# Double-buffered row-sum accumulator in the second operand buffer, and later waits for the constants

A Trainium2 kernel in raw Bass, reviewed for correctness before it was run.

## The reference

~~~python
import numpy as np
import jax
import jax.numpy as jnp
def _softmax(x, axis=-1):
    return jax.nn.softmax(x, axis=axis)
def _gelu(x):
    return jax.nn.gelu(x, approximate=True)
def _silu(x):
    return jax.nn.silu(x)
def _sigmoid(x):
    return jax.nn.sigmoid(x)
def _layernorm(x, axis=-1, eps=1e-05):
    m = jnp.mean(x, axis=axis, keepdims=True)
    v = jnp.var(x, axis=axis, keepdims=True)
    return (x - m) / jnp.sqrt(v + eps)
def _scatter_add(tgt, idx, src, axis=0):
    return tgt.at[idx].add(src)
def _segment_sum(src, seg, n):
    return jax.ops.segment_sum(src, seg, n)
kernel_name = 'mk_adj_resnorm_d4_adj_r2_156093'
def setup_inputs(seed: int=0):
    np.random.seed(seed)
    _w = jnp.asarray
    def _rec_inputs():
        import jax
        import jax.numpy as jnp
        _gk = jax.random.key(seed)
        x = -9.806e-05 + 1 * jax.random.normal(jax.random.fold_in(_gk, 1), (4096, 128), jnp.float32)
        _a = jax.random.bernoulli(jax.random.fold_in(_gk, 2), 0.000488281, (4096, 4096))
        _a = jnp.logical_or(_a, jnp.eye(4096, dtype=bool))
        _af = _a.astype(jnp.float32)
        _af = _af * jax.random.uniform(jax.random.fold_in(_gk, 3), (4096, 4096), jnp.float32, 0.05, 1)
        adj = _af
        return (x, adj)
    x, adj = _rec_inputs()
    def _L0_gnn_setup():
        import jax, jax.numpy as jnp
        import numpy as np
        def _lap_mul(A, x):
            d = 1.0 / jnp.sqrt(jnp.sum(A, axis=-1))
            return d[:, None] * (A @ (d[:, None] * x))
        key = jax.random.key(seed)
        k1, k2, k3, k4, k5, k6 = jax.random.split(key, 6)
        N, D_IN, D_OUT = (2048, 128, 128)
        x = jax.random.normal(k1, (N, D_IN), dtype=jnp.float32)
        A = jax.random.uniform(k2, (N, N), dtype=jnp.float32)
        s1 = 1.0 / np.sqrt(D_IN)
        W1 = jax.random.uniform(k3, (D_IN, D_OUT), minval=-s1, maxval=s1, dtype=jnp.float32)
        b1 = jax.random.uniform(k4, (D_OUT,), minval=-s1, maxval=s1, dtype=jnp.float32)
        W2 = jax.random.uniform(k5, (D_IN, D_OUT), minval=-s1, maxval=s1, dtype=jnp.float32)
        b2 = jax.random.uniform(k6, (D_OUT,), minval=-s1, maxval=s1, dtype=jnp.float32)
        return {'x': x, 'A': A, 'W1': W1, 'b1': b1, 'W2': W2, 'b2': b2, 'sigma': 1, 'k': 4}
    _L0_gnn_all = _L0_gnn_setup()
    _L0_gnn_in = {k: v for k, v in _L0_gnn_all.items() if k in ('W1', 'b1', 'W2', 'b2')}
    del _L0_gnn_all
    def _L1_gnn_setup():
        import jax, jax.numpy as jnp
        import numpy as np
        N = 4096
        D = 128
        key = jax.random.key(seed)
        kx, ka, kw1, kw2 = jax.random.split(key, 4)
        x = jax.random.normal(kx, (N, D), dtype=jnp.float32)
        A = jax.random.uniform(ka, (N, N), dtype=jnp.float32)
        s = 0.05
        W1 = jax.random.normal(kw1, (D, D), dtype=jnp.float32) * s
        b1 = jnp.zeros((D,), dtype=jnp.float32)
        W2 = jax.random.normal(kw2, (D, D), dtype=jnp.float32) * s
        b2 = jnp.zeros((D,), dtype=jnp.float32)
        return {'x': x, 'A': A, 'W1': W1, 'b1': b1, 'W2': W2, 'b2': b2}
    _L1_gnn_all = _L1_gnn_setup()
    _L1_gnn_in = {k: v for k, v in _L1_gnn_all.items() if k in ('W1', 'b1', 'W2', 'b2')}
    del _L1_gnn_all
    def _L2_gnn_setup():
        import jax, jax.numpy as jnp
        import numpy as np
        EPS = 1e-05
        MIN_NORM = 1e-15
        def _norm(x):
            return jnp.maximum(jnp.linalg.norm(x, axis=-1, keepdims=True), MIN_NORM)
        def _artanh(x):
            return jnp.arctanh(jnp.clip(x, -1.0 + EPS, 1.0 - EPS))
        def expmap0(u):
            un = _norm(u)
            return jnp.tanh(un) * u / un
        def logmap0(y):
            yn = _norm(y)
            return _artanh(yn) * y / yn
        def mobius_matvec(W, x):
            mx = x @ W
            xn = _norm(x)
            mxn = _norm(mx)
            res = jnp.tanh(mxn / xn * _artanh(xn)) * mx / mxn
            zero = jnp.all(mx == 0.0, axis=-1, keepdims=True)
            return jnp.where(zero, 0.0, res)
        def mobius_scalar_mul(r, x):
            xn = _norm(x)
            return jnp.tanh(r * _artanh(xn)) * x / xn
        def _clamp_abs(x, eps=1e-10):
            return jnp.where(x >= 0.0, jnp.maximum(x, eps), jnp.minimum(x, -eps))
        key = jax.random.key(seed)
        k1, k2, k3 = jax.random.split(key, 3)
        N, D_IN, D_OUT = (4096, 128, 128)
        AVG_DEG = 64.0
        v = 0.1 * jax.random.normal(k1, (N, D_IN), dtype=jnp.float32)
        X = expmap0(v)
        mask = (jax.random.uniform(k2, (N, N)) < AVG_DEG / N).astype(jnp.float32)
        mask = mask + jnp.eye(N, dtype=jnp.float32)
        A_hat = mask / mask.sum(-1, keepdims=True)
        W = jax.random.uniform(k3, (D_IN, D_OUT), dtype=jnp.float32)
        return {'X': X, 'A_hat': A_hat, 'W': W}
    _L2_gnn_all = _L2_gnn_setup()
    _L2_gnn_in = {k: v for k, v in _L2_gnn_all.items() if k in ('W',)}
    del _L2_gnn_all
    def _L3_gnn_setup():
        import jax, jax.numpy as jnp
        import numpy as np
        EPS = 1e-06
        key = jax.random.key(seed)
        k1, k2, k3 = jax.random.split(key, 3)
        N, F_IN, F_OUT = (4096, 128, 128)
        x = jax.random.normal(k1, (N, F_IN), dtype=jnp.float32)
        adj = jax.random.uniform(k2, (N, N), dtype=jnp.float32)
        stdv = 1.0 / np.sqrt(F_OUT)
        weight = jax.random.uniform(k3, (F_IN, F_OUT), dtype=jnp.float32, minval=-stdv, maxval=stdv)
        return {'x': x, 'adj': adj, 'weight': weight}
    _L3_gnn_all = _L3_gnn_setup()
    _L3_gnn_in = {k: v for k, v in _L3_gnn_all.items() if k in ('weight',)}
    del _L3_gnn_all
    return {'x': x, 'adj': adj, 'L0_gnn_W1': _L0_gnn_in['W1'], 'L0_gnn_b1': _L0_gnn_in['b1'], 'L0_gnn_W2': _L0_gnn_in['W2'], 'L0_gnn_b2': _L0_gnn_in['b2'], 'L1_gnn_W1': _L1_gnn_in['W1'], 'L1_gnn_b1': _L1_gnn_in['b1'], 'L1_gnn_W2': _L1_gnn_in['W2'], 'L1_gnn_b2': _L1_gnn_in['b2'], 'L2_gnn_W': _L2_gnn_in['W'], 'L3_gnn_weight': _L3_gnn_in['weight']}
def reference(x, adj, L0_gnn_W1, L0_gnn_b1, L0_gnn_W2, L0_gnn_b2, L1_gnn_W1, L1_gnn_b1, L1_gnn_W2, L1_gnn_b2, L2_gnn_W, L3_gnn_weight):
    import jax
    import jax.numpy as jnp
    def _L0_gnn_ref(x, A, W1, b1, W2, b2, sigma, k):
        import jax, jax.numpy as jnp
        import numpy as np
        def _lap_mul(A, x):
            d = 1.0 / jnp.sqrt(jnp.sum(A, axis=-1))
            return d[:, None] * (A @ (d[:, None] * x))
        z = _lap_mul(A, x) @ W1 + b1
        z = jax.nn.leaky_relu(z, negative_slope=0.1)
        sq = jnp.sum(z * z, axis=-1)
        d2 = sq[:, None] + sq[None, :] - 2.0 * (z @ z.T)
        d2 = jnp.maximum(d2, 0.0)
        S = jnp.sqrt(d2 + 1e-10)
        S = jnp.exp(-S / (2.0 * sigma))
        order = jnp.argsort(-S, axis=-1)
        ranks = jnp.argsort(order, axis=-1)
        S = jnp.where(ranks < k, S, 0.0)
        A2 = S + A
        out = _lap_mul(A2, x) @ W2 + b2
        return out
    def _L1_gnn_ref(x, A, W1, b1, W2, b2):
        import jax, jax.numpy as jnp
        import numpy as np
        N = 4096
        D = 128
        h = jax.nn.relu(jnp.matmul(A, jnp.matmul(x, W1)) + b1)
        h = jax.nn.relu(jnp.matmul(A, jnp.matmul(h, W2)) + b2)
        return h
    def _L2_gnn_ref(X, A_hat, W):
        import jax, jax.numpy as jnp
        import numpy as np
        EPS = 1e-05
        MIN_NORM = 1e-15
        def _norm(x):
            return jnp.maximum(jnp.linalg.norm(x, axis=-1, keepdims=True), MIN_NORM)
        def _artanh(x):
            return jnp.arctanh(jnp.clip(x, -1.0 + EPS, 1.0 - EPS))
        def expmap0(u):
            un = _norm(u)
            return jnp.tanh(un) * u / un
        def logmap0(y):
            yn = _norm(y)
            return _artanh(yn) * y / yn
        def mobius_matvec(W, x):
            mx = x @ W
            xn = _norm(x)
            mxn = _norm(mx)
            res = jnp.tanh(mxn / xn * _artanh(xn)) * mx / mxn
            zero = jnp.all(mx == 0.0, axis=-1, keepdims=True)
            return jnp.where(zero, 0.0, res)
        def mobius_scalar_mul(r, x):
            xn = _norm(x)
            return jnp.tanh(r * _artanh(xn)) * x / xn
        def _clamp_abs(x, eps=1e-10):
            return jnp.where(x >= 0.0, jnp.maximum(x, eps), jnp.minimum(x, -eps))
        XW = mobius_matvec(W, X)
        sq = jnp.sum(XW * XW, axis=-1, keepdims=True)
        gamma = 2.0 / jnp.maximum(1.0 - sq, EPS)
        nominator = A_hat @ (gamma * XW)
        denominator = _clamp_abs(A_hat @ (gamma - 1.0))
        two_mean = nominator / denominator
        m = mobius_scalar_mul(0.5, two_mean)
        r = A_hat.sum(-1, keepdims=True)
        AXW = mobius_scalar_mul(r, m)
        return expmap0(jax.nn.relu(logmap0(AXW)))
    def _L3_gnn_ref(x, adj, weight):
        import jax, jax.numpy as jnp
        import numpy as np
        EPS = 1e-06
        N = adj.shape[0]
        a_tilde = adj + jnp.eye(N, dtype=adj.dtype)
        d_inv_sqrt = jax.lax.rsqrt(jnp.sum(adj, axis=1) + EPS)
        adj_norm = d_inv_sqrt[:, None] * a_tilde * d_inv_sqrt[None, :]
        support = x @ weight
        return adj_norm @ support
    x = _layernorm(x + _L0_gnn_ref(x, adj, L0_gnn_W1, L0_gnn_b1, L0_gnn_W2, L0_gnn_b2, 1, 4), axis=-1)
    x = _layernorm(x + _L1_gnn_ref(x, adj, L1_gnn_W1, L1_gnn_b1, L1_gnn_W2, L1_gnn_b2), axis=-1)
    x = _layernorm(x + _L2_gnn_ref(x, adj, L2_gnn_W), axis=-1)
    x = _layernorm(x + _L3_gnn_ref(x, adj, L3_gnn_weight), axis=-1)
    return x
_drawn_inputs = setup_inputs
def setup_inputs(seed=0):
    import zlib
    import numpy as np
    out = dict(_drawn_inputs(seed))
    spreads = {'L1_gnn_b1': (0.0, 0.1), 'L1_gnn_b2': (0.0, 0.1)}
    factors = {}
    for name, (base, spread) in spreads.items():
        noise = np.random.default_rng([zlib.crc32(name.encode()), seed]).standard_normal(out[name].shape)
        drawn = base * np.exp(spread * noise) if base else spread * noise
        out[name] = jnp.asarray(drawn.astype(out[name].dtype))
    for name, factor in factors.items():
        out[name] = (out[name] * factor).astype(out[name].dtype)
    return out
~~~

## The kernel before

This version passed the check below.

Parts that the change does not touch are left out, as marked.

~~~python
import math
import numpy as np
import concourse.bass as bass
from concourse import mybir
from concourse.alu_op_type import AluOpType as ALU
from contextlib import ExitStack
F32 = mybir.dt.float32
F32R = mybir.dt.float32r
U32 = mybir.dt.uint32
ACT = mybir.ActivationFunctionType
AX = mybir.AxisListType
N, D, P = 4096, 128, 128
PANELS = 4
PW = N // PANELS
KT = PW // P
PIECES = 16
JT = N // P // PIECES
BANK = 512
CH = PW // BANK
RAW = 8
HI = 4
LN_EPS, L3_EPS, TOP = 1e-5, 1e-6, 4
CLIP, MIN_NORM, TINY = float(np.float32(1.0 - 1e-5)), 1e-15, 1e-10
ARTANH_CLIP = 0.5 * math.log((1.0 + CLIP) / (1.0 - CLIP))
SUMS, SMOOTH, KNN, GCN1, GCN2, HYPER, NORMED = range(7)
BUF = {SMOOTH: 0, KNN: 0, GCN1: 1, GCN2: 0, HYPER: 1, NORMED: 0}
ZBUF = 1
PER_X = PIECES // PANELS
EARLY = [(p * PIECES + t, p, (t + PER_X * p) % PIECES) for p in range(1, PANELS)
         for t in range(PIECES - PER_X * p, PIECES)]
LATE = ([(2, q) for q in range(8, 12)] + [(1, q) for q in range(4, 8)] + [(3, q) for q in range(12, 16)]
        + [(2, q) for q in range(12, 16)] + [(1, q) for q in range(8, 16)] + [(0, q) for q in range(16)])
SUMMED = PANELS * PIECES
SMOOTHED = EARLY + [(SUMMED + i, p, q) for i, (p, q) in enumerate(LATE)]
DONE_AT = {p: len(LATE) - 1 - [a for a, _ in LATE][::-1].index(p) for p in range(PANELS)}
assert sorted((p, q) for _, p, q in SMOOTHED) == [(p, q) for p in range(PANELS) for q in range(PIECES)]
assert len(LATE) % RAW == 0 and len(EARLY) % HI == 0
LATE_ENDS = [[(SUMS, 3, i)] if i < 8 else [] for i in range(12)] + [[(SMOOTH, 3, 2 * i), (SMOOTH, 3, 2 * i + 1)] for i in range(8)]\
    + [[(SMOOTH, 2, 2 * i), (SMOOTH, 2, 2 * i + 1)] for i in range(8)] + [[(SMOOTH, 1, i)] for i in range(12)]
assert len(LATE_ENDS) == len(LATE)
POOL_FIRST = [n % 4 != 3 if n < SUMMED else n % 4 == 3 for n, _, _ in SMOOTHED]
POOL_Q = {KNN: (), GCN1: (3, 7, 11, 15), GCN2: (3, 7, 11, 15),
          HYPER: (0, 2, 4, 6, 8, 10, 12, 14), NORMED: (3, 7, 11, 15)}
G_PE = (4, 6, 7, 9, 11, 12, 13)
G_DVE = tuple(q for q in range(PIECES) if q not in G_PE)
STREAMED = range(SMOOTH, NORMED + 1)
NEAR = -1
def build(nc, at, x, w01, b01, w02, b02, w11, b11, w12, b12, w2, w3, out):
    x_dram = {SUMS: x, NEAR: x, KNN: x, GCN2: nc.dram_tensor("x_after_0", [PANELS, P, KT * D], F32).ap(),
              HYPER: nc.dram_tensor("x_after_1", [PANELS, P, KT * D], F32).ap(),
              NORMED: nc.dram_tensor("x_after_2", [PANELS, P, KT * D], F32).ap()}
    scaled_rows = nc.dram_tensor("scaled_rows", [N, D], F32).ap()
    ctx = ExitStack()
    with ctx:
        def sem(name):
            return ctx.enter_context(nc.semaphore(name))
        arena_bytes = 211968
        ctx.enter_context(nc.sbuf_tensor("arena", [P, arena_bytes // 4], F32))
        base = nc.sbuf_base - arena_bytes
        top = [base]
        def at_byte(name, shape, dtype, offset):
            return nc.alloc_sbuf_tensor_at(name, [P, *shape], dtype, offset=offset)
        def place(name, shape, dtype):
            size = 4
            for s in shape:
                size *= s
            offset = top[0]
            top[0] += (size + 31) // 32 * 32
            assert top[0] <= base + arena_bytes, name
            return at_byte(name, shape, dtype, offset), offset
        raw, raw_at = place("raw", [RAW, JT, PW], F32)
        low = at_byte("low", [RAW, JT, PW], F32R, raw_at)
        high, high_at = place("high", [HI, JT, PW], F32R)
        scores = [at_byte(f"scores{i}", [N], F32, high_at + i * 4 * N) for i in range(2)]
        xh = [place(f"xh{i}", [N // P, D], F32R)[0] for i in range(2)]
        xl = [place(f"xl{i}", [N // P, D], F32R)[0] for i in range(2)]
        zh = xh[ZBUF][:, :, :].rearrange("p t d -> p (t d)")
        zl = xl[ZBUF][:, :, :].rearrange("p t d -> p (t d)")
        d_bc, d_at = place("d_bc", [N], F32)
        h_rows = at_byte("h_rows", [N], F32R, d_at)
        gathered = at_byte("gathered", [KT, TOP, D], F32, d_at)
        g_sum = at_byte("g_sum", [PW], F32, d_at)
        g_whole = at_byte("g_whole", [PW], F32, d_at + 4 * PW)
        t0, t0_at = place("t0", [PW], F32)
        t1, _ = place("t1", [PW], F32)
        t2, _ = place("t2", [PW], F32)
        a_sum = at_byte("a_sum", [JT, PW], F32, t0_at)
        xr, _ = place("xr", [PW], F32)
        w_names = ("w01", "w02", "w11", "w12", "w2", "w3")
        w = {n: place(n + "_sb", [D], F32)[0] for n in w_names}
        b02_bc, _ = place("b02_bc", [D], F32)
        b_cols, _ = place("b_cols", [3], F32)
        ident, _ = place("ident", [P], F32)
        ones, _ = place("ones", [P], F32)
        neg_half, _ = place("neg_half", [P], F32)
        ones_r, _ = place("ones_r", [P], F32R)
        z_tile_h = [place(f"z_tile_h{i}", [P], F32R)[0] for i in range(2)]
        z_tile_l = [place(f"z_tile_l{i}", [P], F32R)[0] for i in range(2)]
        top_v, _ = place("top_v", [KT, 8], F32)
        top_i, _ = place("top_i", [KT, 8], U32)
        near_i, _ = place("near_i", [N // P, TOP], U32)
        near_s, _ = place("near_s", [N // P, TOP], F32)
        ids, _ = place("ids", [KT, TOP], U32)
        dist, _ = place("dist", [KT, TOP], F32)
        a_rows, _ = place("a_rows", [N // P], F32)
        d_col, _ = place("d_col", [N // P], F32)
        s_col, _ = place("s_col", [N // P], F32)
        d2_col, _ = place("d2_col", [N // P], F32)
# ... lines 109 to 115 left out
        ps = ctx.enter_context(nc.psum_tensor("ps", [P, 8 * BANK], F32))
        E0, E1 = 4 * BANK, 6 * BANK
        e0, e1 = ps[:, E0:E0 + PW], ps[:, E1:E1 + PW]
        def acc(p, lo=0, n=PW, s=None):
            if s == SMOOTH and p == 3:
                return ps[:, E0 + lo:E0 + lo + n]
            return ps[:, bass.ds(p % 2 * PW + lo, n)]
        def part(t, p, n=PW):
            return t[:, bass.ds(p * n, n)]
        def rows(t):
# ... lines 126 to 140 left out
        S = {}
# ... lines 142 to 153 left out
        class Chain:
            def __init__(self, eng, name, per):
                self.eng, self.sem, self.per = eng, flag(name), per
            def begin(self, p):
                self.p, self.k = p, 0
            def link(self, *ins, apart=False):
                for i in ins:
                    self.k += 1
# ... lines 162 to 174 left out
        def slot_use(s, p, q):
            return 16 * (2 * (4 * (s - KNN) + p) + q // RAW + (SUMMED + len(LATE)) // RAW + 1)
        def low_count(s, p, q):
            mine = q in POOL_Q[s]
# ... lines 179 to 187 left out
        XR_USERS = (SUMS, NEAR, KNN, GCN2, HYPER, NORMED)
# ... lines 189 to 192 left out
        def _(sp):
            sp.sem_inc(raw_free, RAW)
            in_turn = [(p, (t + PER_X * p) % PIECES) for p in range(PANELS) for t in range(PIECES)] + LATE
            for n, (p, q) in enumerate(in_turn):
                sp.wait_ge(raw_free, n + 1)
                sp.dma_start(raw[:, n % RAW, :, :], at[p, q]).then_inc(loaded[n % RAW], 16)
            with sp.Fori(0, NORMED - KNN + 1) as s:
                with sp.Fori(0, PANELS) as p:
                    for q in range(PIECES):
                        n = sp.snap((s * PANELS + p) * PIECES + (SUMMED + len(LATE) + q + 1))
                        sp.wait_ge(raw_free, n)
                        sp.dma_start(raw[:, q % RAW, :, :], at[bass.ds(p, 1), q].rearrange("o p j i -> (o p) j i"))\
                          .then_inc(loaded[q % RAW], 16)
        @block.gpsimd
        def _(pool):
            pool.memset(ident[:, :], 0.0).then_inc(consts_up, 1)
            pool.memset(ones[:, :], 1.0).then_inc(consts_up, 1)
            pool.memset(neg_half[:, :], -0.5).then_inc(consts_up, 1)
            pool.wait_ge(consts_up, 3)
            pool.affine_select(out=ident[:, :], in_=ident[:, :], compare_op=ALU.not_equal, fill=1.0,
                               base=0, pattern=[[-1, P]], channel_multiplier=1).then_inc(consts_up, 1)
            pool.tensor_copy(ones_r[:, :], ones[:, :]).then_inc(consts_up, 1)
            pool.sem_inc(flag("staging_free"), 2)
            pool.memset(g_parts[:, 2 * N // P:].bitcast(F32), 0.0).then_inc(flag("g_padded"), 1)
            pool.sem_inc(g_used, KT)
            pool.wait_ge(consts_in, 16 * 10)
            def low_part(s, p, q):
                slot = q % RAW
                pool.wait_ge(hi_ready, piece(s, p, q) + 1)
                if s == HYPER and q in G_DVE:
                    pool.wait_ge(flag("g_sum_steps"), weighed(p, q))
                pool.tensor_tensor(low[:, slot], raw[:, slot], high[:, q % HI].bitcast(F32), ALU.subtract)\
                    .then_inc(lo_pool, 1)
            def finish(s, p, q):
                if s == NORMED and q == 1:
                    pool.wait_ge(xr_in, 16 * xr_count(NORMED, p))
                    pool.wait_ge(flag("normed_acc"), 1 + p)
                    pool.tensor_tensor(rows(t1[:, :]), rows(xr[:, :]), bc(part(s_col, p, KT)), ALU.mult)\
                        .then_inc(flag("normed_sx"), 1)
            def panel(s, p, done, dp):
                for q in range(PIECES):
                    if q in POOL_Q[s]:
                        low_part(s, p, q)
                    finish(done, dp, q)
            for m, (n, _, _) in enumerate(SMOOTHED):
                if POOL_FIRST[m]:
                    pool.wait_ge(hi_ready, m + 1)
                    if n < SUMMED:
                        pool.wait_ge(flag("sums_steps"), n + 1)
                    pool.tensor_tensor(low[:, n % RAW], raw[:, n % RAW], high[:, m % HI].bitcast(F32), ALU.subtract)\
                        .then_inc(lo_pool, 1)
            pool.wait_ge(flag("z_low"), PANELS)
            with pool.Fori(0, PANELS) as p:
                for k in range(KT):
                    pool.wait_ge(flag("staging_free"), KT * p + k + 1)
                    for src, dst in ((zh, z_tile_h), (zl, z_tile_l)):
                        pool.tensor_copy(dst[k % 2][:, :], src[:, bass.ds(p * PW + k * P, P)].bitcast(F32))\
                            .then_inc(flag("staged"), 1)
            pool.wait_ge(rows_stored, 16 + 16 * PANELS)
            with pool.Fori(0, PANELS) as p:
                for k in range(KT):
                    pool.wait_ge(g_used, KT * p + k + 1)
                    pool.tensor_copy(ids[:, k, :], near_i[:, bass.ds(p * KT + k, 1), :].rearrange("p o k -> p (o k)"))\
                        .then_inc(flag("ids_up"), 1)
                    wait_apart(pool, flag("ids_up"), KT * p + k + 1)
                    for n in range(TOP):
                        pool.indirect_dma_start(
                            out=gathered[:, k, n, :], out_offset=None, in_=scaled_rows[:, :],
                            in_offset=bass.IndirectOffsetOnAxis(ap=ids[:, k, n:n + 1], axis=0),
                        ).then_inc(gathers[k], 16)
                pool.wait_ge(xr_in, 16 * xr_count(KNN, p))
                pool.tensor_tensor(rows(xr[:, :]), rows(xr[:, :]),
                                   b02_bc[:, :].unsqueeze(1).to_broadcast([P, KT, D]), ALU.add)\
                    .then_inc(flag("knn_xb"), 1)
            for s in range(GCN1, NORMED + 1):
                panel(s, 0, s - 1, 3)
                with pool.Fori(1, PANELS) as p:
                    panel(s, p, s, p - 1)
            for q in range(PIECES):
                finish(NORMED, 3, q)
        @block.scalar
        def _(act):
            for dst, src in ((w["w01"], w01), (w["w02"], w02), (w["w11"], w11), (w["w12"], w12), (w["w2"], w2),
                             (w["w3"], w3)):
                act.dma_start(dst[:, :], src).then_inc(consts_in, 16)
            act.dma_start(b02_bc[:, :], b02.partition_broadcast(P)).then_inc(consts_in, 16)
            for i, b in enumerate((b01, b11, b12)):
                act.dma_start(b_cols[:, i:i + 1], b.rearrange("(p o) -> p o", o=1)).then_inc(consts_in, 16)
            act.sem_inc(flag("scores_out"), 4)
            act.wait_ge(consts_in, 16 * 10)
            near_chain = Chain(act, "near_act", 1)
            def high_part(s, p, q):
                act.wait_ge(loaded[q % RAW], slot_use(s, p, q))
                act.wait_ge(raw_free, consumed(s, p, q) - HI)
                act.activation(high[:, q % HI], raw[:, q % RAW], ACT.Copy).then_inc(hi_ready, 1)
            def high_early(m):
                n = SMOOTHED[m][0]
                act.wait_ge(loaded[n % RAW], 16 * (n // RAW + 1))
                if m >= HI:
                    act.wait_ge(raw_free, RAW + SMOOTHED[m - HI][0] + 1)
                act.activation(high[:, m % HI], raw[:, n % RAW], ACT.Copy).then_inc(hi_ready, 1)
            def load_x(user, p):
                act.wait_ge(xr_used, xr_count(user, p))
# ... lines 296 to 302 left out
            def read_acc(p, func=ACT.Copy, **kw):
                act.activation(t0[:, :], acc(p), func, **kw).then_inc(acc_free, 1)
            def finish(s, p, q):
                if q == 0 and s in XR_USERS:
                    load_x(s, p)
                if s == SUMS:
# ... lines 309 to 311 left out
                    if q == 3:
                        act.wait_ge(flag("sums_dx"), p + 1)
                        act.activation(tiles(xh[0], p), rows(t2[:, :]), ACT.Copy).then_inc(flag("sums_xh"), 1)
                    if q == 4:
                        act.wait_ge(flag("sums_d_bc"), p + 1)
                        act.activation(part(d_bc, p, PW), e1, ACT.Copy).then_inc(flag("d_bc_up"), 1)
                if s == SMOOTH:
                    if q == 5:
                        act.wait_ge(flag("smooth_w"), smooth_ended(p))
                        act.activation(t1[:, :], e0, ACT.Identity, bias=b_cols[:, 0:1]).then_inc(flag("smooth_b"), 1)
                    if q == 7:
                        act.wait_ge(flag("smooth_z"), smooth_ended(p))
                        act.activation(part(zh, p, PW), t1[:, :], ACT.Copy).then_inc(flag("z_high"), 1)
                        act.activation(t2[:, :], t1[:, :], ACT.Square).then_inc(flag("z_square"), 1)
                    if q == 10:
                        act.wait_ge(flag("z_norms"), smooth_ended(p))
                        act.activation(part(h_rows, p, PW), e1, ACT.Copy).then_inc(flag("h_high"), 1)
                        act.activation(part(sq_col, p, KT), ps[:, E0:E0 + KT], ACT.Copy).then_inc(flag("sq_col_up"), 1)
                if s == NEAR:
# ... lines 331 to 340 left out
                    if q == 7:
                        act.wait_ge(flag("near_dx"), p + 1)
                        act.activation(tiles(xh[0], p), rows(t0[:, :]), ACT.Copy).then_inc(flag("near_xh"), 1)
                        act.dma_start(scaled_rows[bass.ds(p * PW, PW), :].rearrange("(t p) d -> p t d", p=P),
                                      rows(t0[:, :])).then_inc(rows_stored, 16)
                if s == KNN:
                    if q == 5:
# ... lines 348 to 354 left out
                if s == GCN1:
# ... lines 356 to 361 left out
                    if q == 9:
                        act.wait_ge(flag("gcn1_rows"), p + 1)
                        act.activation(tiles(xh[BUF[GCN2]], p), rows(e1), ACT.Copy).then_inc(flag("gcn1_xh"), 1)
                if s == GCN2:
                    if q == 1:
# ... lines 367 to 377 left out
                    if q == 8:
                        act.wait_ge(flag("gcn2_xt"), p + 1)
                        act.activation(t0[:, :], e0, ACT.Copy).then_inc(flag("gcn2_xt_read"), 1)
                        act.wait_ge(flag("gcn2_ratio"), p + 1)
                        act.activation(c[:, 5, :], c[:, 5, :], ACT.Ln).then_inc(flag("gcn2_ln"), 1)
# ... lines 383 to 397 left out
                if s == HYPER:
# ... lines 399 to 411 left out
                    if q == 7:
                        act.wait_ge(flag("hyper_u"), p + 1)
                        act.activation(t0[:, :], t1[:, :], ACT.Square).then_inc(flag("hyper_u_sq"), 1)
                    if q == 8:
                        act.wait_ge(flag("hyper_u_norm"), p + 1)
# ... lines 417 to 436 left out
            def rounded_x(s, p):
                src = {KNN: t2, GCN2: t1, HYPER: t0}[s]
                act.wait_ge(flag(f"new_x{s}"), p + 1)
                act.activation(tiles(xh[BUF[s + 1]], p), rows(src[:, :]), ACT.Copy).then_inc(flag(f"new_xh{s}"), 1)
            def panel(s, p, done, dp):
                for q in range(PIECES):
# ... lines 443 to 456 left out
            def scores_out(p, q):
# ... lines 458 to 460 left out
                for r in range(2):
                    pair = q % 2 * 2 + r
                    act.wait_ge(flag("scores_up"), 4 * (KT * p + k) + pair + 1)
                    act.activation(scores[k % 2][:, pair * PW:(pair + 1) * PW], ps[:, pair * PW:(pair + 1) * PW],
                                   ACT.Copy).then_inc(flag("scores_out"), 1)
            for q in range(PIECES):
# ... lines 467 to 476 left out
                panel(s, 0, s - 1, 3)
                with act.Fori(1, PANELS) as p:
                    panel(s, p, s, p - 1)
            for q in range(PIECES):
                finish(NORMED, 3, q)
            act.wait_ge(x_stored[NORMED], 16 + 16 * PANELS)
        @block.vector
        def _(dve):
            TT, TS, STT = dve.tensor_tensor, dve.tensor_scalar, dve.scalar_tensor_tensor
            near = Chain(dve, "near_dve", 3)
            picks = Chain(dve, "picks_dve", TOP * KT)
            ln = {s: Chain(dve, f"norm_dve{s}", n) for s, n in
                  ((KNN, 2 + 2 * KT + 1), (GCN2, 2 * KT + 1), (HYPER, 2 * KT + 1), (NORMED, 2 + 2 * KT + 1))}
            mob = Chain(dve, "mobius_dve", 17)
            hyp = Chain(dve, "hyper_dve", 23)
            dve.sem_inc(flag("searched"), 2)
            dve.sem_inc(acc_free, 2)
            for which in (xr_used, *(flag(n) for n in ("normed_acc", "g_whole_up", "hyper_den", "den_rows_up", "sums_read"))):
                dve.sem_inc(which, 1)
            for which in (rows_stored, *x_stored.values()):
                dve.sem_inc(which, 16)
            dve.wait_ge(consts_in, 16 * 10)
            dve.wait_ge(consts_up, 5)
            TT(pick[:, :], ident[:, 0:1], ident[:, 1:2], ALU.add).then_inc(consts_up, 1)
            def add_piece(p, q):
                n = PIECES * p + q
                dve.wait_ge(loaded[n % RAW], 16 * (n // RAW + 1))
                if q == 0:
                    dve.wait_ge(flag("sums_read"), 1 + p)
                    ins = dve.tensor_copy(a_sum[:, :, :], raw[:, 0])
                else:
                    dve.wait_ge(flag("sums_steps"), n)
                    ins = TT(a_sum[:, :, :], a_sum[:, :, :], raw[:, q % RAW], ALU.add)
                ins.then_inc(flag("sums_steps"), 1)
            def low_early(m):
                n = SMOOTHED[m][0]
                dve.wait_ge(hi_ready, m + 1)
                if n < SUMMED:
                    dve.wait_ge(flag("sums_steps"), n + 1)
                TT(low[:, n % RAW], raw[:, n % RAW], high[:, m % HI].bitcast(F32), ALU.subtract).then_inc(lo_dve, 1)
            def low_part(s, p, q):
                slot = q % RAW
                dve.wait_ge(hi_ready, piece(s, p, q) + 1)
                if s == HYPER and q in G_DVE:
                    dve.wait_ge(flag("g_sum_steps"), weighed(p, q))
                TT(low[:, slot], raw[:, slot], high[:, q % HI].bitcast(F32), ALU.subtract).then_inc(lo_dve, 1)
            def weigh_piece(p, q):
                dve.wait_ge(hi_ready, piece(HYPER, p, q) + 1)
                for j in range(JT):
                    n = JT * q + j
                    if n == 0:
                        dve.wait_ge(flag("g_whole_up"), 1 + p)
                        ins = TS(g_sum[:, :], raw[:, 0, 0], g_col[:, 0:1], None, ALU.mult)
                    else:
                        dve.wait_ge(flag("g_sum_steps"), weighed(p, q) - JT + j)
                        ins = STT(g_sum[:, :], raw[:, q % RAW, j], g_col[:, n:n + 1], g_sum[:, :], ALU.mult, ALU.add)
                    ins.then_inc(flag("g_sum_steps"), 1)
                if q == G_DVE[-1]:
                    dve.wait_ge(flag("g_sum_steps"), weighed(p, q))
                    dve.wait_ge(flag("hyper_den"), 1 + p)
                    dve.tensor_copy(g_whole[:, :], g_sum[:, :]).then_inc(flag("g_whole_up"), 1)
            def variances(s, p, src):
                ch = ln[s]
                ch.link(*[dve.bn_stats(stats[:, k, :], rows(src[:, :])[:, k, :]) for k in range(KT)], apart=True)
                ch.link(*[dve.bn_aggr(mv[:, k, :], stats[:, k, :]) for k in range(KT)])
                TS(c[:, 14, :], mv[:, :, 1], LN_EPS, None, ALU.add).then_inc(flag(f"var_up{s}"), 1)
            def normalise(s, p, src):
                ch = ln[s]
# ... lines 545 to 568 left out
            def finish(s, p, q):
                if s == SUMS:
                    if q == 0:
                        dve.wait_ge(flag("sums_read"), 1 + p + 1)
                        dve.tensor_copy(part(a_rows, p, KT), ps[:, E1:E1 + KT]).then_inc(flag("a_rows_up"), 1)
                        dve.tensor_copy(c[:, 0, :], ps[:, E1:E1 + KT]).then_inc(flag("a_rows_up"), 1)
                        TS(c[:, 1, :], ps[:, E1:E1 + KT], L3_EPS, None, ALU.add).then_inc(flag("sums_shifted"), 1)
                    if q == 2:
                        dve.wait_ge(flag("sums_roots"), p + 1)
# ... lines 578 to 589 left out
                if s == SMOOTH:
                    if q == 1:
                        dve.wait_ge(raw_free, RAW + SUMMED + DONE_AT[p] + 1)
                        dve.wait_ge(flag("d_bc_up"), PANELS)
                        TT(t0[:, :], acc(p, s=SMOOTH), part(d_bc, p, PW), ALU.mult).then_inc(acc_free, 1)
                    if q == 6:
                        dve.wait_ge(flag("smooth_b"), smooth_ended(p))
# ... lines 597 to 601 left out
                    if q == 11:
# ... lines 603 to 607 left out
                        dve.wait_ge(flag("h_low"), 2 * smooth_ended(p))
                        STT(h, h.bitcast(F32), ident[:, 0:1], t2[:, :], ALU.mult, ALU.add).then_inc(flag("h_up"), 1)
                if s == NEAR:
                    if q == 0:
                        near.begin(p)
                        dve.wait_ge(flag("sq_col_up"), PANELS)
                        near.link(STT(dist[:, :, :], top_v[:, :, 0:TOP], -2.0, bc(part(sq_col, p, KT), TOP),
                                      ALU.mult, ALU.add))
                        TS(dist[:, :, :], dist[:, :, :], 0.0, TINY, ALU.max, ALU.add).then_inc(flag("near_d2"), 1)
                        near.link(dve.tensor_copy(tiles(near_i, p), top_i[:, :, 0:TOP]))
                    if q == 3:
                        dve.wait_ge(flag("near_s_up"), p + 1)
                        near.link(dve.tensor_reduce(out=c[:, 1, :], in_=tiles(near_s, p), op=ALU.add, axis=AX.X))
                        near.end()
                        TT(c[:, 0, :], c[:, 1, :], part(a_rows, p, KT), ALU.add).then_inc(flag("near_sums"), 1)
                    if q == 6:
                        dve.wait_ge(flag("near_roots"), p + 1)
# ... lines 625 to 674 left out
                if s == GCN2:
                    if q == 4:
                        dve.wait_ge(flag("gcn2_rows"), p + 1)
                        dve.wait_ge(xr_in, 16 * xr_count(s, p))
                        ln[s].begin(p)
                        TT(t1[:, :], e0, xr[:, :], ALU.add).then_inc(xr_used, 1)
                        dve.wait_ge(xr_used, 1 + xr_count(s, p))
                        variances(s, p, t1)
# ... lines 683 to 706 left out
                    if q == 12:
# ... lines 708 to 714 left out
                        mob.link(TS(c[:, 10, :], c[:, 10, :], 2.0, None, ALU.mult))
                        TS(part(g_col, p, KT), c[:, 10, :], -1.0, None, ALU.add).then_inc(flag("gcn2_g"), 1)
                        mob.link(TT(c[:, 10, :], c[:, 10, :], c[:, 5, :], ALU.mult))
                        mob.end()
# ... lines 719 to 726 left out
                if s == HYPER:
# ... lines 728 to 764 left out
                    if q == 9:
# ... lines 766 to 769 left out
                        dve.wait_ge(xr_in, 16 * xr_count(s, p))
                        TT(t1[:, :], t1[:, :], xr[:, :], ALU.add).then_inc(xr_used, 1)
                        dve.wait_ge(xr_used, 1 + xr_count(s, p))
                        ln[s].begin(p)
# ... lines 774 to 822 left out
                search(0, k)
            with dve.Fori(1, PANELS) as p:
                dve.wait_ge(flag("searched"), 2 + KT * p)
                finish(NEAR, p - 1, 0)
                for k in range(KT):
                    search(p, k)
                    for q in (2 * k + 1, 2 * k + 2):
                        finish(NEAR, p - 1, q)
            dve.wait_ge(flag("searched"), 2 + N // P)
            panel(KNN, 0, NEAR, 3)
            with dve.Fori(1, PANELS) as p:
                panel(KNN, p, KNN, p - 1)
            for s in range(GCN1, NORMED + 1):
                panel(s, 0, s - 1, 3)
                with dve.Fori(1, PANELS) as p:
                    panel(s, p, s, p - 1)
            for q in range(PIECES):
                finish(NORMED, 3, q)
        @block.tensor
        def _(pe):
            mm = pe.matmul
            pe.wait_ge(consts_in, 16 * 10)
            pe.wait_ge(consts_up, 6)
            def chunk(t, i):
                return t[:, i * BANK:(i + 1) * BANK]
            def by_weights(name, src, weights):
                for i in range(CH):
                    last = mm(chunk(e0, i), weights[:, :], chunk(src, i), start=True, stop=True)
                last.then_inc(flag(name), 1)
            def by_tiles(name, dst, src, right):
                for k in range(KT):
                    last = mm(dst[:, k * D:(k + 1) * D], src[:, k * P:(k + 1) * P], right[:, :], start=True, stop=True)
                last.then_inc(flag(name), 1)
            def turned(name, dst, src):
                for k in range(KT):
                    last = pe.transpose(dst[:, k * D:(k + 1) * D], src[:, k * P:(k + 1) * P], ident[:, :])
                last.then_inc(flag(name), 1)
            def sums_down(name, col, *srcs):
                for k in range(KT):
                    for i, src in enumerate(srcs):
                        last = mm(ps[:, col + k:col + k + 1], src[:, k * P:(k + 1) * P], ones[:, 0:1],
                                  start=i == 0, stop=i == len(srcs) - 1)
                last.then_inc(flag(name), 1)
            def add_turned(name, p, src):
# ... lines 867 to 870 left out
            def weigh(q, a, first=False, last=False):
                for j in range(JT):
                    n = JT * q + j
                    at_col = 2 * ((PANELS - 1 - n // KT) * KT + n % KT)
                    factors = g_parts[:, at_col:at_col + P]
                    for i in range(CH):
                        mm(chunk(e1, i), factors, chunk(a[:, j], i), start=first and j == 0,
                           stop=last and j == JT - 1)
            def product(s, p, q):
                b, slot, stays = BUF[s], q % RAW, s in (KNN, NORMED)
                if q == 0:
                    pe.wait_ge(acc_free, evictions(s, p) - 2)
                if q % 4 == 0 and isinstance(p, int):
                    pe.wait_ge(x_ready[s], q // 4 + 1)
                pe.wait_ge(hi_ready, piece(s, p, q) + 1)
                for j in range(JT):
                    for x_part in (xh[b], xl[b]):
                        for i in range(CH):
                            mm(acc(p, i * BANK, BANK), x_part[:, JT * q + j, :], chunk(high[:, q % HI, j], i),
# ... lines 890 to 921 left out
            def finish(s, p, q):
# ... lines 923 to 946 left out
                if s == GCN1:
                    if q == 3:
                        pe.wait_ge(acc_free, evictions(s, p))
                        by_weights("gcn1_w", t0, w["w11"])
                    if q == 7:
                        pe.wait_ge(flag("gcn1_h"), p + 1)
                        by_tiles("gcn1_rows", e1, t1, w["w12"])
                if s == GCN2:
                    if q == 2:
                        pe.wait_ge(acc_free, evictions(s, p))
                        turned("gcn2_rows", e0, t0)
                    if q == 6:
                        pe.wait_ge(flag(f"y_up{s}"), p + 1)
                        turned("gcn2_xt", e0, t2)
                    if q == 8:
                        pe.wait_ge(flag("gcn2_xt_read"), p + 1)
                        by_tiles("gcn2_mx", e0, t0, w["w2"])
                if s == HYPER:
                    if q == 2:
                        pe.wait_ge(acc_free, evictions(s, p))
                        turned("hyper_rows", e0, t0)
                        pe.wait_ge(flag("g_whole_up"), 1 + p + 1)
                        pe.wait_ge(flag("den_rows_up"), 1 + p + 1)
                        for k in range(KT):
                            mm(acc(p, k, 1), g_whole[:, k * P:(k + 1) * P], ones[:, 0:1], start=True, stop=False)
                            last = mm(acc(p, k, 1), t1[:, k * P:(k + 1) * P], pick[:, :], start=False, stop=True)
                        last.then_inc(flag("hyper_den"), 1)
                    if q == 6:
                        pe.wait_ge(flag("hyper_norm"), p + 1)
                if s == NORMED:
                    if q == 2:
                        pe.wait_ge(flag("normed_sx"), p + 1)
                        add_turned("normed_acc", p, t1)
                    if q == 6:
                        pe.wait_ge(acc_free, evictions(s, p))
                        by_tiles("normed_rows", e0, t0, w["w3"])
            def panel(s, p, done, dp):
                for q in range(PIECES):
                    finish(done, dp, q)
                    product(s, p, q)
            def read_sums(p):
                pe.wait_ge(flag("sums_steps"), PIECES * (p + 1))
                if p > 0:
                    pe.wait_ge(flag("d_bc_up"), p)
                sums_down("sums_read", E1, a_sum[:, 0], a_sum[:, 1])
            streamed_as = {n: m for m, (n, _, _) in enumerate(SMOOTHED)}
            for p in range(PANELS):
                for t in range(PIECES):
                    if p > 0:
                        finish(SUMS, p - 1, t - 4)
                    n = PIECES * p + t
                    if n in streamed_as:
                        product_early(streamed_as[n])
                    else:
                        pe.wait_ge(flag("sums_steps"), n + 1)
                        pe.sem_inc(raw_free, 1)
                read_sums(p)
            for i, ends in enumerate(LATE_ENDS):
                for end in ends:
                    finish(*end)
                product_early(len(EARLY) + i)
            for q in range(PIECES):
                finish(SMOOTH, 0, q)
            pe.wait_ge(flag("h_up"), PANELS)
            pe.wait_ge(flag("z_low"), PANELS)
            pe.wait_ge(flag("sq_col_up"), PANELS)
            with pe.Fori(0, PANELS) as p:
                for k in range(KT):
                    pe.wait_ge(flag("staged"), 2 * (KT * p + k + 1))
                    for i in range(8):
                        if i % CH == 0:
                            pe.wait_ge(flag("scores_out"), 4 * (KT * p + k) + i // CH + 1)
                        dst = chunk(ps, i)
                        mm(dst, z_tile_h[k % 2][:, :], chunk(zh, i), start=True, stop=False)
                        mm(dst, z_tile_h[k % 2][:, :], chunk(zl, i), start=False, stop=False)
                        last = mm(dst, z_tile_l[k % 2][:, :], chunk(zh, i), start=False, stop=False)
                        if i == 7:
                            last.then_inc(flag("staging_free"), 1)
# ... lines 1025 to 1037 left out
def kernel(**inputs):
# ... lines 1039 to 1041 left out
    nc = bacc.Bacc("TRN2", target_bir_lowering=False, num_devices=1)
    at = np.ascontiguousarray(np.asarray(inputs["adj"]).T.reshape(PIECES, JT, P, PANELS, PW).transpose(3, 0, 2, 1, 4))
    x = np.ascontiguousarray(np.asarray(inputs["x"]).reshape(PANELS, KT, P, D).transpose(0, 2, 1, 3)
                             .reshape(PANELS, P, KT * D))
# ... lines 1046 to 1050 left out
    args = [nc.dram_tensor(n, a.shape, mybir.dt.from_np(a.dtype), kind="ExternalInput").ap() for n, a in arrays.items()]
    out = nc.dram_tensor("out", [PANELS, P, KT * D], F32, kind="ExternalOutput").ap()
# ... lines 1053 to 1057 left out
~~~

## The change

The first pass adds the adjacency pieces of each panel into an accumulator, which the TensorEngine then reduces to row sums. The change gives that accumulator two halves, placed in the second high-part buffer that stands empty until the smoothing stage writes z. The VectorEngine can then start the next panel while the previous one is still being reduced. The waits for the constants leave the head of three engine programs: Pool's and PE's move to a later place, before the first use, and DVE's wait for `consts_in` is dropped, so that summing no longer waits for the constant loads.

~~~diff
--- before.py
+++ after.py
@@ -71,21 +71,22 @@
         raw, raw_at = place("raw", [RAW, JT, PW], F32)
         low = at_byte("low", [RAW, JT, PW], F32R, raw_at)
         high, high_at = place("high", [HI, JT, PW], F32R)
         scores = [at_byte(f"scores{i}", [N], F32, high_at + i * 4 * N) for i in range(2)]
-        xh = [place(f"xh{i}", [N // P, D], F32R)[0] for i in range(2)]
+        (xh0, _), (xh1, xh1_at) = [place(f"xh{i}", [N // P, D], F32R) for i in range(2)]
+        xh = [xh0, xh1]
+        a_sum = at_byte("a_sum", [2, JT, PW], F32, xh1_at)
         xl = [place(f"xl{i}", [N // P, D], F32R)[0] for i in range(2)]
         zh = xh[ZBUF][:, :, :].rearrange("p t d -> p (t d)")
         zl = xl[ZBUF][:, :, :].rearrange("p t d -> p (t d)")
         d_bc, d_at = place("d_bc", [N], F32)
         h_rows = at_byte("h_rows", [N], F32R, d_at)
         gathered = at_byte("gathered", [KT, TOP, D], F32, d_at)
         g_sum = at_byte("g_sum", [PW], F32, d_at)
         g_whole = at_byte("g_whole", [PW], F32, d_at + 4 * PW)
-        t0, t0_at = place("t0", [PW], F32)
+        t0, _ = place("t0", [PW], F32)
         t1, _ = place("t1", [PW], F32)
         t2, _ = place("t2", [PW], F32)
-        a_sum = at_byte("a_sum", [JT, PW], F32, t0_at)
         xr, _ = place("xr", [PW], F32)
         w_names = ("w01", "w02", "w11", "w12", "w2", "w3")
         w = {n: place(n + "_sb", [D], F32)[0] for n in w_names}
         b02_bc, _ = place("b02_bc", [D], F32)
@@ -214,9 +215,8 @@
             pool.tensor_copy(ones_r[:, :], ones[:, :]).then_inc(consts_up, 1)
             pool.sem_inc(flag("staging_free"), 2)
             pool.memset(g_parts[:, 2 * N // P:].bitcast(F32), 0.0).then_inc(flag("g_padded"), 1)
             pool.sem_inc(g_used, KT)
-            pool.wait_ge(consts_in, 16 * 10)
             def low_part(s, p, q):
                 slot = q % RAW
                 pool.wait_ge(hi_ready, piece(s, p, q) + 1)
                 if s == HYPER and q in G_DVE:
@@ -247,8 +247,9 @@
                     pool.wait_ge(flag("staging_free"), KT * p + k + 1)
                     for src, dst in ((zh, z_tile_h), (zl, z_tile_l)):
                         pool.tensor_copy(dst[k % 2][:, :], src[:, bass.ds(p * PW + k * P, P)].bitcast(F32))\
                             .then_inc(flag("staged"), 1)
+            pool.wait_ge(consts_in, 16 * 10)
             pool.wait_ge(rows_stored, 16 + 16 * PANELS)
             with pool.Fori(0, PANELS) as p:
                 for k in range(KT):
                     pool.wait_ge(g_used, KT * p + k + 1)
@@ -494,20 +495,20 @@
             for which in (xr_used, *(flag(n) for n in ("normed_acc", "g_whole_up", "hyper_den", "den_rows_up", "sums_read"))):
                 dve.sem_inc(which, 1)
             for which in (rows_stored, *x_stored.values()):
                 dve.sem_inc(which, 16)
-            dve.wait_ge(consts_in, 16 * 10)
             dve.wait_ge(consts_up, 5)
             TT(pick[:, :], ident[:, 0:1], ident[:, 1:2], ALU.add).then_inc(consts_up, 1)
             def add_piece(p, q):
                 n = PIECES * p + q
                 dve.wait_ge(loaded[n % RAW], 16 * (n // RAW + 1))
                 if q == 0:
-                    dve.wait_ge(flag("sums_read"), 1 + p)
-                    ins = dve.tensor_copy(a_sum[:, :, :], raw[:, 0])
+                    if p > 1:
+                        dve.wait_ge(flag("sums_read"), p)
+                    ins = dve.tensor_copy(a_sum[:, p % 2], raw[:, 0])
                 else:
                     dve.wait_ge(flag("sums_steps"), n)
-                    ins = TT(a_sum[:, :, :], a_sum[:, :, :], raw[:, q % RAW], ALU.add)
+                    ins = TT(a_sum[:, p % 2], a_sum[:, p % 2], raw[:, q % RAW], ALU.add)
                 ins.then_inc(flag("sums_steps"), 1)
             def low_early(m):
                 n = SMOOTHED[m][0]
                 dve.wait_ge(hi_ready, m + 1)
@@ -840,10 +841,8 @@
                 finish(NORMED, 3, q)
         @block.tensor
         def _(pe):
             mm = pe.matmul
-            pe.wait_ge(consts_in, 16 * 10)
-            pe.wait_ge(consts_up, 6)
             def chunk(t, i):
                 return t[:, i * BANK:(i + 1) * BANK]
             def by_weights(name, src, weights):
                 for i in range(CH):
@@ -987,9 +986,9 @@
             def read_sums(p):
                 pe.wait_ge(flag("sums_steps"), PIECES * (p + 1))
                 if p > 0:
                     pe.wait_ge(flag("d_bc_up"), p)
-                sums_down("sums_read", E1, a_sum[:, 0], a_sum[:, 1])
+                sums_down("sums_read", E1, a_sum[:, p % 2, 0], a_sum[:, p % 2, 1])
             streamed_as = {n: m for m, (n, _, _) in enumerate(SMOOTHED)}
             for p in range(PANELS):
                 for t in range(PIECES):
                     if p > 0:
@@ -999,8 +998,11 @@
                         product_early(streamed_as[n])
                     else:
                         pe.wait_ge(flag("sums_steps"), n + 1)
                         pe.sem_inc(raw_free, 1)
+                if p == 0:
+                    pe.wait_ge(consts_in, 16 * 10)
+                    pe.wait_ge(consts_up, 6)
                 read_sums(p)
             for i, ends in enumerate(LATE_ENDS):
                 for end in ends:
                     finish(*end)
~~~

## The check

The check is the build for the chip, then a run in the instruction-level simulator with its race detector on. The run must end, and the outputs must be finite and agree with the reference within bounds. The ways it can end:

A. it passes
B. a data race: two accesses to the same memory (SBUF, PSUM or DRAM) that nothing orders, a PSUM bank conflict among them
C. a semaphore race: a wait that different increments can meet, or an increment or clear that is not ordered with a wait and can change what the wait sees
D. deadlock or hang: instructions wait on each other for ever, whether the build finds the cycle, the simulator stops, or the run times out
E. NaN or inf turns up in an output or on the way
F. wrong values: finite, but they differ from the reference by more than the check allows
G. a read of memory that was never written or still holds another tile's data, or an access out of bounds
H. the build refuses the kernel: no space, an operand or instruction that the hardware rules do not allow, or a check of the builder such as low-precision accumulation
I. the chip stops the program with an error

## The review, before the run

**Space.** `xh1` holds 32·128 = 4096 floats per partition. `a_sum` is now `[2, JT, PW]` = 2·2·1024 = 4096 floats at `xh1_at`, an exact fit that does not reach `xl0`. The arena layout is otherwise unchanged. F32 and F32R views of the same bytes already exist in `raw`/`low` and `d_bc`/`h_rows`. No shown line still uses `t0_at`.

**Accumulator halves.** DVE writes half `p % 2` and PE reads it in `read_sums(p)`.
- Write to read: `pe.wait_ge(flag("sums_steps"), PIECES * (p + 1))` covers all 16 steps of the panel.
- Read to overwrite: `sums_read` starts at 1 through DVE's `sem_inc` and stands at p+2 after `read_sums(p)`. Panel p must wait for the reduction of p-2, which brings the value to p. The code waits for exactly `p` when `p > 1`, so panel 2 waits for 2 and panel 3 for 3.
- Panels 0 and 1 write fresh halves and need no wait.
- Inside a panel, `dve.wait_ge(flag("sums_steps"), n)` still orders each add after the one before it.

**The removed wait at q == 0.** Panel p formerly waited for `sums_read` ≥ 1+p. `finish(SUMS, p-1, 0)` on DVE waits for the same value before it reads PSUM E1, so the PSUM read keeps its own guard. The smallest t of a streamed piece within its panel is t = 4, in panel 3, and each in-place `low` write waits for its own `sums_steps`. PE's next write of row sums to E1 still waits for `d_bc_up`.

**Semaphore counts.** DVE's initial increment of `sums_read` precedes every `sums_steps`, so PE's first increment is ordered after it. `sums_steps` has one in-order producer. Its 17th increment no longer waits for the 16th, but consecutive DVE increments already occur on `lo_dve`. A later increment cannot falsely satisfy PE's wait for 16.

**Reuse of xh1 as zh.** This is the place that deserves the least trust. ACT writes `part(zh, p, PW)` at SMOOTH q = 7. Panel 3 comes first and lands on `a_sum[1, 1]`, which `read_sums(3)` reads.
- That write waits for `smooth_z`, whose DVE work waits for `smooth_b`.
- ACT signals `smooth_b` after `smooth_w`, a PE step in the LATE sequence and so after `read_sums(3)` in PE order.
- PE matmuls finish in program order (the Trainium skill, "TensorE: Matmul & The Clock Gate"), so all accumulator reads are over.
- The last DVE writes are ordered through `sums_steps` = 64.
- SMOOTH products read `xh[0]`/`xl[0]`, since `BUF[SMOOTH]` is 0. `near_xh` also writes `xh[0]`. KNN's output goes to `xh[1]` only after the search is done with `zh`.

**Moved constant waits.**
- PE: `EARLY` starts at p = 1, so panel 0 on PE consists only of waits and `sem_inc(raw_free, 1)`. `consts_in` ≥ 160 and `consts_up` ≥ 6 precede the first matmul, in `read_sums(0)`.
- Pool: its first DMA-loaded constant is `b02_bc` in the KNN loop, after the moved wait. The `low` subtractions and z staging use none.
- DVE: `pick` needs `ident`, and `consts_up` ≥ 5 stays. The biases in `b_cols` are applied by ACT, which keeps its own wait, and later DVE work follows PE or ACT signals.
- Initial credits: PE formerly met DVE's initial `sem_inc`s through `consts_up`. It now meets them through `sums_steps`, which follows them in DVE's program.

**Deadlock.** ACT issues the ten constant loads before any wait, so PE's new wait always ends. Every DVE wait is weaker than before, and panel 2 waits for a reduction that needs only panel 0.

**Uninitialised reads, shapes, numerics.** `t0` and `t1` are fully written in SMOOTH before the shown uses. `a_sum[:, p % 2]` and `raw[:, 0]` are both `[P, JT, PW]`, and p is a Python integer in these loops. The addition order is unchanged.

Chances: A 89%, B 4%, C 2%, D 2%, E 0.5%, F 1%, G 0.5%, H 1%, I 0%.

Forecast: A

## The result

The version failed with a semaphore race.

~~~text
SemaphoreRace: PE (I-5289) increments semaphore 108:raw_free from 40 to 41 and is not ordered after SP (I-178)'s wait for it >= 37, which can be met by PE (I-5224) (incremented it to 37) and also by this update: on hardware the wait may pass after either.
~~~

## The repair

A later version passed the same check. Against the failing version:

~~~diff
--- before.py
+++ after.py
@@ -992,18 +992,19 @@
             for p in range(PANELS):
                 for t in range(PIECES):
                     if p > 0:
                         finish(SUMS, p - 1, t - 4)
                     n = PIECES * p + t
                     if n in streamed_as:
                         product_early(streamed_as[n])
                     else:
                         pe.wait_ge(flag("sums_steps"), n + 1)
+                        pe.wait_ge(raw_free, RAW + n)
                         pe.sem_inc(raw_free, 1)
                 if p == 0:
                     pe.wait_ge(consts_in, 16 * 10)
                     pe.wait_ge(consts_up, 6)
                 read_sums(p)
             for i, ends in enumerate(LATE_ENDS):
                 for end in ends:
                     finish(*end)
                 product_early(len(EARLY) + i)
~~~

## Why

The semaphore in the message is `raw_free`, which hands slots of `raw` back to SP. SP starts it with `sp.sem_inc(raw_free, RAW)`, so it begins at 8. PE then adds one per piece. Where `n in streamed_as`, the increment belongs to `product_early` (its body is left out). Otherwise it is the bare `pe.sem_inc(raw_free, 1)`. After piece n the value is 8 + n + 1.

**Placing the two updates.** The value 37 belongs to n = 28. The step from 40 to 41 belongs to n = 32. `EARLY` streams t = 12 to 15 of panel 1, so n = 28 to 31 go through `product_early`. Piece n = 32 is panel 2, t = 0, and takes the bare `sem_inc`. SP's wait for 37 is trip n = 36 of `sp.wait_ge(raw_free, n + 1)`. That trip reloads slot 36 % 8 = 4, which held piece 28.

**Why the order is missing.** A semaphore op on PE's sequencer does not wait for earlier matmuls to complete. The Trainium skill page "PSUM — Partial Sum Buffer" says the sequencer waits only for their dispatch. The wait directly before the bare increment for n = 32 is `pe.wait_ge(flag("sums_steps"), n + 1)`, that is for 33.

Before the change, that wait was enough:
- `sums_steps` = 33 came from DVE's `add_piece(2, 0)`.
- That step waited for `sums_read` ≥ 1 + 2 = 3. The semaphore starts at 1, so 3 means `read_sums(1)` was complete.
- `read_sums(1)` follows `product_early(0)` to `product_early(3)` on PE, and matmuls finish in order. Updates 37 to 40 had therefore landed.

After the change, the `sums_read` wait in `add_piece(2, 0)` is `dve.wait_ge(flag("sums_read"), p)`, which is 2. That is `read_sums(0)`, which stands before those products. The load of piece 32 needs only `raw_free` ≥ 33, supplied by n = 24. The first four `high_early` calls wait for no `raw_free`. In the shown lines, nothing now orders the bare increment after the products' increments.

With 28 pieces released the value is 36. If n = 32's increment lands first it makes 37, and SP's wait passes while piece 28 is still in use. In the simulated run the increments came in count order (40 to 41). The detector reports that the order is not forced. Panel 3 has a similar shape: n = 40 to 47 are streamed, n = 48 is bare, and DVE's `sums_read` wait there is met by `read_sums(1)`, though the load of piece 48 already needs n = 40's increment.

**The repair.** `pe.wait_ge(raw_free, RAW + n)` makes the bare increment wait until all n earlier increments have landed. For n = 32 it waits for 40, so pieces 28 to 31 have been released. This cures the fault, because `raw_free` again rises in piece order and each value means that the matching slots are free. The line covers n = 48 too. It cannot hang on itself, since the increments it needs belong to earlier PE instructions or to SP's initial 8. For n = 0 it waits for exactly those 8.

The later version passed with nothing else changed from the failing one. The place of `a_sum` in `xh1`, its two halves and the moved `consts_in` and `consts_up` waits therefore pass the check as they stand; the second half is what allowed the weaker wait.

**Not settled.** The body of `product_early` and DVE's main order are left out. DVE's `finish(SUMS, 1, 0)` also waits for `sums_read` ≥ 3; the message implies that it does not stand before `add_piece(2, 0)`. Restoring the old wait for 1 + p on DVE should also restore the order, but would give up the overlap (not run).

## On a chip

Harm is possible on a chip: by the skill page on PSUM, a sequencer semaphore op can fire while earlier matmuls are still in flight, so SP could load piece 36 into slot 4 while PE still needs piece 28, and the smoothing products could come out wrong. This rests on that page and on the slot arithmetic in the code; whether real timing opens the window was not run.

## The review in hindsight

The review's count section argues about `sums_read` and `sums_steps` and does not mention `raw_free`. It says "A later increment cannot falsely satisfy PE's wait for 16", but the same question was never put to `raw_free`, which sits in the next statement after a wait on `sums_steps`.

The section on the removed wait names what guards the PSUM read, the in-place `low` writes and PE's next write to E1, and stops there. It did not ask what else the wait had ordered. The wait for `1 + p` also tied PE's bare `sem_inc` at a panel's start to the completion of the matmuls before it.

The review did quote "PE matmuls finish in program order", yet did not ask whether `pe.sem_inc` belongs to that order. It saw the bare increments in panel 0, where no product precedes them.

Counting would have pointed to the fault before any run. `EARLY` puts n = 28 to 31 on the matmul side and n = 32 on the bare side. `add_piece(2, 0)` went from waiting for 3 to waiting for 2, and `read_sums(0)` stands before `product_early(0)`. The section on deadlock notes "Every DVE wait is weaker than before", which was the cue to list every order that the stronger wait had carried.

## What to carry to other kernels

When a wait is weakened because its buffer has been doubled, list every order that ran through it, including orders between two instructions of the same engine. On an engine that mixes increments attached to matmuls with bare semaphore ops on one counter, the bare op does not wait for the matmuls to complete. Check at each switch from one kind to the other that something forces the count to rise in order; the repair here used a wait on the counter's own previous value.
